# A change to a kernel

A Trainium2 kernel in raw Bass. Each change is traced through the code before it is run; then its result is given, and at the end why.

## The inputs

The reference program's inputs, by name, type and shape:

~~~text
x: float32 [16, 128, 256]
fside_S2_0: float32 [128]
ctx_2048: float32 [16, 128, 256]
L0_attn_W_Q: float32 [16, 256, 128]
L0_attn_b_Q: float32 [16, 128]
L0_attn_W_K: float32 [16, 256, 128]
L0_attn_b_K: float32 [16, 128]
L0_attn_W_V: float32 [16, 256, 128]
L0_attn_b_V: float32 [16, 128]
L0_attn_W_O: float32 [16, 128, 256]
L0_attn_b_O: float32 [256]
L0_xattn_k: float32 [16, 256]
L0_ffn_gate_w: float32 [16, 256]
L0_ffn_expert_gate_up: float32 [16, 352, 256]
L0_ffn_expert_down: float32 [16, 256, 176]
L0_ffn_shared_gate_up: float32 [1408, 256]
L0_ffn_shared_down: float32 [256, 704]
L0_ffn_shared_gate_vec: float32 [1, 256]
~~~

## The kernel

This version passes the check below. Parts that the changes do not touch are left out, as marked.

~~~python
import numpy as np
import concourse.bass as bass
from concourse import mybir
from contextlib import ExitStack
F32 = mybir.dt.float32
F32R = mybir.dt.float32r
ALU = mybir.AluOpType
ACT = mybir.ActivationFunctionType
AX = mybir.AxisListType
BATCH, SEQ, D = 16, 128, 256
HEADS, DH = 16, 128
PAIRS = HEADS // 2
GB = 4
GROUPS = BATCH // GB
# ... lines 15 to 23 left out
W_USES = [W_AT.count(i) for i in range(WRING)]
W_NTH = [W_AT[:p].count(W_AT[p]) for p in range(PAIRS)]
W_BEFORE = [max(q for q in range(p + PAIRS) if W_AT[q % PAIRS] == W_AT[p]) for p in range(PAIRS)]
RANKS = 8
FILTERS = SEQ // RANKS
EXPERTS, TOPK, INTER, SHARED = 16, 4, 176, 704
IREST = INTER - 128
SBLK = 2 * SHARED // 128
SCH = (SHARED + 127) // 128
SLAST = SHARED - 128 * (SCH - 1)
LG = EXPERTS + 2
TOKENS = BATCH * SEQ
SLOTS = (TOKENS * TOPK + EXPERTS * 127) // 128
EROWS = TOKENS + 128
ROWS = EXPERTS * EROWS + 128
PARTS = 4
XW = D + 2 * TOPK + 1
TOKEN_AT = D + 2 * TOPK
# ... lines 42 to 48 stand in the diff
TURNS = ((0, True), (1, True), (0, False), (2, True), (3, True), (1, False))
TURN_AT = (2, 2, 0, 1, 0, 1)
TURN_OF = {True: (0, 1, 3, 4), False: (2, 5)}
SHARED_OF = (0, 2, 1, 3)
SHARED_AT = (0, 1, 1, 0)
def gus_part(q):
    return slice(q * SBLK * 128 // PARTS, (q + 1) * SBLK * 128 // PARTS)
def gus_parts(i):
    return -(-min(2 * i + 2, SBLK) * PARTS // SBLK)
EARLY = EXPERTS // 2
PARTS_DOWN = EXPERTS // GB
def by_dma(t):
    return PAIRS <= t < PAIRS * GROUPS - 2
def dma_before(t):
    return min(max(t - PAIRS, 0), PAIRS * (GROUPS - 1) - 2)
def pe_before(t):
    return t - dma_before(t)
# ... lines 66 to 72 stand in the diff
U32 = mybir.dt.uint32
I32 = mybir.dt.int32
BF16 = mybir.dt.bfloat16
def decoder(nc, x_in, wqkv_in, bqk_in, bv_in, wo_in, bo_in, trig_in, mask_in, ident_in,
            ctx_in, ctxt_in, skip_in, toep_in, same_in, gate_in, gue_in, gus_in, down_in, down2_in, downs_in,
            count_in, route_in, out):
    rows_dram = nc.dram_tensor("xs", (ROWS, XW), F32, kind="Internal").ap()
    sums_dram = [nc.dram_tensor(f"sums{i}", (TOKENS + 128, D), F32, kind="Internal").ap() for i in range(SUMS)]
    w_dram = nc.dram_tensor("w_dram", (PAIRS, 2, 128, CH, PW), F32, kind="Internal").ap()
    wo_dram = nc.dram_tensor("wo_dram", (PAIRS, 2, 128, 2, D), F32, kind="Internal").ap()
    prob_dram = nc.dram_tensor("prob_dram", (2, 2, GB * SEQ * 2, SEQ), U16, kind="Internal").ap()
    with ExitStack() as ctx:
        def sb(name, shape, dt=F32, c=ctx):
            return c.enter_context(nc.sbuf_tensor(name, shape, dt))
        def bank(name):
            return ctx.enter_context(nc.psum_tensor(name, [128, 512], F32))
        def sem(name):
# ... lines 90 to 102 left out
        count = sb("count", [128, 2, 128], BF16)
# ... lines 104 to 115 left out
        found = sb("found", [128, SLOTS])
        token_at = sb("token_at", [128, SLOTS], U32)
# ... lines 118 to 135 left out
        before = sb("before", [128, EXPERTS])
# ... lines 137 to 140 left out
        tctx = ExitStack()
# ... lines 142 to 167 left out
        tctx.close()
# ... lines 169 to 174 left out
        wctx = ExitStack()
        sb("before_wo", [128, (CROSS_AT + 4 * GB * D) // 4], c=wctx)
        wo_raw = sb("wo_raw", [128, HEADS, D], c=wctx)
        wctx.close()
        xctx = ExitStack()
# ... lines 180 to 184 left out
        kctx = ExitStack()
        th_early = sb("th_early", [128, CH, GT], F32R, kctx)
        tl_early = sb("tl_early", [128, CH, GT], F32R, kctx)
        kctx.close()
# ... lines 189 to 195 left out
        xctx.close()
        ectx = ExitStack()
        gctx = ExitStack()
        gus_raw = sb("gus_raw", [128, CH, SBLK * 128], c=gctx)
        gctx.close()
        gus_lo = sb("gus_lo", [128, CH, SBLK * 128], F32R, ectx)
        gus_hi = sb("gus_hi", [128, CH, SBLK * 128], F32R, ectx)
        dns = sb("dns", [128, SCH, D], c=ectx)
# ... lines 204 to 207 left out
        gctx = ExitStack()
        ysb = [sb(f"ysb{i}", [128, D], c=gctx) for i in range(YBUFS)]
        eh = [sb(f"eh{i}", [128, 256], c=gctx) for i in range(2)]
        eht = [sb(f"eht{i}", [128, 128], c=gctx) for i in range(2)]
        rest_hi = [sb(f"rest_hi{i}", [128, 128], F32R, gctx) for i in range(2)]
        rest_lo = [sb(f"rest_lo{i}", [128, 128], F32R, gctx) for i in range(2)]
        gctx.close()
        th += [sb("th1", [128, CH, GT], F32R, ectx), th_early]
        tl += [sb("tl1", [128, CH, GT], F32R, ectx), tl_early]
        gctx = ExitStack()
        xe_all = sb("xe_all", [128, 4, XW], c=gctx)
        xe = [xe_all[:, i, :] for i in range(4)]
        gctx.close()
        xh = sb("xh", [128, GB, XW], c=ectx)
        gctx = ExitStack()
        xe_hi = [sb(f"xe_hi{i}", [128, CH, 128], F32R, gctx) for i in range(2)]
        xe_lo = [sb(f"xe_lo{i}", [128, CH, 128], F32R, gctx) for i in range(2)]
        gctx.close()
        again = sb("again", [128, GB, D], c=ectx)
        gctx = ExitStack()
# ... lines 228 to 236 stand in the diff
        ectx.close()
        x_in_sem = [sem(f"x_loaded{g}") for g in range(GROUPS)]
        x_half_sem = sem("x_half_loaded")
        ident_loaded = sem("ident_loaded")
        small_loaded = sem("small_loaded")
        wo_loaded = sem("wo_loaded")
        wo_hi_done = sem("wo_hi_done")
        wo_lo_done = sem("wo_lo_done")
        z_hi_done = sem("z_hi_done")
        z_lo_done = sem("z_lo_done")
        raw_loaded = [sem(f"raw_loaded{i}") for i in range(2)]
        w_stored = [sem(f"w_stored{i}") for i in range(WRING)]
        w_loaded = [sem(f"w_loaded{i}") for i in range(WRING)]
        w_hi_done = sem("w_hi_done")
        w_lo_done = sem("w_lo_done")
        stats_done = sem("stats_done")
# ... lines 253 to 331 left out
        hm_done = sem("hm_done")
# ... lines 333 to 339 left out
        eh_done = sem("eh_done")
        eht_ready = sem("eht_ready")
        eht_taken = sem("eht_taken")
        rest_hi_done = sem("rest_hi_done")
        rest_lo_done = sem("rest_lo_done")
# ... lines 345 to 348 left out
        comb_done = sem("comb_done")
# ... lines 350 to 352 left out
        y_stored = [sem(f"y_stored{i}") for i in range(SUMS)]
        diag_ready, spread, spread_taken, matched, id_ready = [sem(n) for n in ("diag_ready", "spread", "spread_taken", "matched", "id_ready")]
        ys_loaded = [[sem(f"ys_loaded{i}_{j}") for j in range(GROUPS)] for i in range(SUMS)]
# ... lines 356 to 367 left out
        def _(sp):
# ... lines 369 to 387 left out
            for p in range(PAIRS):
# ... lines 389 to 406 left out
                if p == 3:
# ... lines 408 to 413 left out
                    sp.dma_start(count[:], count_in).then_inc(consts_loaded, 16)
# ... lines 415 to 436 left out
            def prob_store(t, h):
                sp.wait_ge(planes_ready, 2 * dma_before(t) + h + 1)
                rows = prob_dram[t % 2, h].rearrange("(b q i) k -> q b i k", b=GB, i=2)
                sp.dma_start(rows, planes[h][:]).then_inc(prob_stored, 16)
# ... lines 441 to 447 left out
            for g in range(1, GROUPS):
                for p in range(PAIRS):
# ... lines 450 to 466 left out
                    if g == 1 and p >= PAIRS - SUMS:
                        rows = sums_dram[p - PAIRS + SUMS].rearrange("(n p) d -> p n d", p=128)
                        sp.dma_start(rows, zeros[:, 0:D].unsqueeze(1).to_broadcast([128, TOKENS // 128 + 1, D])).then_inc(sums_zero, 16)
# ... lines 470 to 485 left out
            sp.wait_ge(sums_zero, 16 * SUMS)
# ... lines 487 to 491 left out
            sp.dma_start(dne[:], down_in).then_inc(down_loaded, 16)
            sp.wait_ge(tails_ready, 1)
            for e in range(EXPERTS):
                tail = bass.ds(sp.value_load(tails[0:1, e:e + 1], min_val=0, max_val=ROWS - 128), 128)
                sp.dma_start(rows_dram[tail, :], rows_dram[EXPERTS * EROWS:ROWS, :]).then_inc(tails_filled, 16)
            sp.wait_ge(tails_filled, 16 * EXPERTS)
            for g in range(GROUPS):
                sp.wait_ge(scattered[g], 16 * GB * TOPK)
            sp.wait_ge(table_ready, 1)
            def slot_rows(s):
                return bass.ds(sp.value_load(table[1:2, s:s + 1], min_val=0, max_val=ROWS - 128), 128)
            def slot_load(s):
                sp.dma_start(xe[s % 4][:], rows_dram[slot_rows(s), :]).then_inc(xe_loaded[s % 4], 16)
            for s in range(4):
                slot_load(s)
            for s in range(SLOTS - 4):
# ... lines 508 to 518 stand in the diff
                for b in (GB * j, GB * j + 2):
                    if j == GROUPS - 1:
                        sp.wait_ge(acc_added, b + 2)
                    sp.dma_start(out[:, b:b + 2, :], x[:, b:b + 2, :]).then_inc(stored, 16)
            sp.wait_ge(stored, 16 * BATCH // 2)
        SMALL = 5 * 16
        @block.tensor
        def _(pe):
            pe.wait_ge(ident_loaded, 16)
            for _ in range(9):
                nc.tensor.matmul(banks[7][:, 0:128], ident[:], ident[:], start=True, stop=True)
            def product3(o, parts):
                n = len(parts)
                for i, (lh, ll, rh, rl) in enumerate(parts):
                    nc.tensor.matmul(o, lh, rh, start=(i == 0), stop=False)
                    nc.tensor.matmul(o, lh, rl, start=False, stop=False)
                    last = nc.tensor.matmul(o, ll, rh, start=False, stop=(i == n - 1))
# ... lines 536 to 561 left out
            def token_ranks(g, bank):
# ... lines 563 to 566 left out
                nc.tensor.matmul(o, count[:, 0, :], chosen[:].rearrange("p b e -> p (b e)"),
                                 start=True, stop=False)
                last = nc.tensor.matmul(o, count[:, 1, :],
                                        run[:, GB * g:GB * (g + 1), :].rearrange("p b e -> p (b e)"),
                                        start=False, stop=True)
                if g == GROUPS - 1:
                    last = nc.tensor.matmul(bank[:, 128:128 + EXPERTS], count[:, 1, :], run[:, BATCH, :],
                                            start=False, stop=True, skip_group_check=True)
                last.then_inc(rank_ready, 1)
            def product3_at(o, parts, at=0):
                n = len(parts)
                for i, (lh, ll, rh, rl) in enumerate(parts):
# ... lines 579 to 703 left out
                        pe.wait_ge(skip_taken, 2 * h + 3 - i)
                if h >= 0 and p >= 4 and i < 3:
                    pe.wait_ge(y_taken, FILTERS * h + 4 * (p - 4) + (1, 4, 3)[i])
            def shared_block(blk, o, q):
                f = slice(blk * 128, (blk + 1) * 128)
                return product3_at(o[:], [(gus_hi[:, c, f], gus_lo[:, c, f], th[q][:, c, :], tl[q][:, c, :])
                                       for c in range(CH)])
            def shared_gate(k, i):
                n, q = k * SCH + i, SHARED_AT[k]
                if k == 0:
                    pe.wait_ge(gus_lo_done, gus_parts(i))
                if n == 0:
                    pe.wait_ge(s_taken, 2 * PAIRS * GROUPS)
                if i == 0:
                    pe.wait_ge(tl_done, CH * ((2, 3, 5, 4)[k] + 1))
                if n > 1:
# ... lines 720 to 727 stand in the diff
                if n == 0:
# ... lines 729 to 737 stand in the diff
            def shared_up(k, i):
                shared_gate(k, i)
                if i < SCH - 1:
                    shared_rise(k, i)
            def step(g, p, live, first):
                s = g * PAIRS + p
                order = value_order(g, p, live)
                def project_values(half):
                    q = (p - 1) % PAIRS
                    pe.wait_ge(qk_used, s * 4 - 2 + half)
                    for b in range(2):
                        t = (2 * half + b) * SEQ
                        last = product3(v_bank[half][:, b * 256:(b + 1) * 256],
                                        [(xt_hi[:, c, t:t + SEQ], xt_lo[:, c, t:t + SEQ],
                                          w_hi[:, W_AT[q], c, VV:VV + 256], w_lo[:, W_AT[q], c, VV:VV + 256])
                                         for c in range(CH)])
# ... lines 754 to 816 left out
                if p == 1 and g == GROUPS:
                    shared_gate(0, 0)
                if live(1):
# ... lines 820 to 823 left out
                    for b in range(GB):
                        t = slice(b * SEQ, (b + 1) * SEQ)
                        for i in range(2):
                            for h in range(2):
                                rows = slice(64 * h, 64 * h + 64)
                                last = nc.tensor.matmul(score[h][:, t], rot[0][i][rows, t], rot[1][i][rows, t],
# ... lines 830 to 832 left out
                if by_pe:
# ... lines 834 to 836 left out
                    if p == 1 and g == GROUPS:
                        shared_rise(0, 0)
# ... lines 839 to 849 left out
                for i, col in enumerate((QE, QO, KE, KO)):
# ... lines 851 to 879 left out
                if p == 1 and g == GROUPS:
                    pe.wait_ge(tl_done, CH * 3)
                    token_turn(3)
                    shared_gate(0, 1)
            attention(step)
            def shared_down(k, i):
                n = k * SCH + i
                pe.wait_ge(hm_done, n + 1)
                if n == 0:
                    pe.wait_ge(down_loaded, 16)
                    pe.wait_ge(acc_taken, 2 * GROUPS)
                if i == 0 and k:
                    pe.wait_ge(acc_added, GB * k)
                if i == 0 and k == GROUPS - 1:
                    pe.wait_ge(ey_taken, SLOTS)
                for b in (0, 2, 1, 3):
                    rows = slice(0, 128)
                    if i == SCH - 1:
                        rows = slice(128 - SLAST, 128) if b < 2 else slice(0, SLAST)
                    last = nc.tensor.matmul(banks[6 + b // 2][:, (b % 2) * D:(b % 2 + 1) * D],
                                            hs[n % 2][rows, b * 128:(b + 1) * 128], dns[rows, i, :],
                                            start=(i == 0 and b % 2 == 0), stop=(i == SCH - 1), skip_group_check=True)
                last.then_inc(hm_used, 1)
# ... lines 903 to 910 left out
            def slot_up(s, e):
                pe.wait_ge(eh_lo_done, s + 1)
                if s >= 2:
                    pe.wait_ge(eh_done, s - 1)
# ... lines 915 to 919 left out
            def slot_turn(s):
                pe.wait_ge(eh_done, s + 1)
                if s >= 2:
                    pe.wait_ge(eht_taken, s - 1)
                    pe.wait_ge(rest_lo_done, s - 1)
# ... lines 925 to 927 left out
            def slot_down(s, e):
                pe.wait_ge(eht_taken, s + 1)
# ... lines 930 to 939 left out
                pe.wait_ge(rest_lo_done, s + 1)
                nc.tensor.matmul(o, rest_lo[s % 2][:], w2, start=False, stop=True).then_inc(ey_ready, 1)
            def slot_expert(s):
                return bass.ds(pe.value_load(table[0:1, s:s + 1], min_val=0, max_val=EXPERTS - 1), 1)
            def unit(k, i):
                shared_up(k, i)
                n = k * SCH + i - 1
                if n >= 0 and not (k == 2 and i == 0) and not (k == 3 and i == 0):
                    shared_down(n // SCH, n % SCH)
# ... lines 949 to 956 left out
            shared_rise(0, 1)
            token_logits(2, banks[0])
            shared_gate(0, 2)
            pe.wait_ge(logit_taken, 3)
            cross_turn_v(last)
            shared_rise(0, 2)
            shared_down(0, 0)
# ... lines 964 to 966 left out
            shared_down(0, 1)
            pe.wait_ge(skip_taken, 2 * GROUPS)
            conv(0, 3)
            unit(0, 3)
# ... lines 971 to 973 left out
            unit(0, 4)
            pe.wait_ge(rank_taken, 3)
            conv(5, 9)
            unit(0, 5)
            conv(9, 12)
            unit(1, 0)
            conv(12, FILTERS)
            unit(1, 1)
            pe.wait_ge(y_taken, FILTERS * GROUPS)
            cross_back(last)
            unit(1, 2)
            shared_up(1, 3)
            pe.wait_ge(back_added, 2 * GROUPS)
            token_turn(4)
            shared_down(1, 2)
            token_logits(last, banks[0])
            unit(1, 4)
            token_ranks(last, banks[1])
            unit(1, 5)
            pe.wait_ge(logit_taken, GROUPS)
            pe.wait_ge(cnt_taken, 1)
            token_turn(5)
            shared_down(1, SCH - 1)
            unit(2, 0)
            unit(2, 1)
            unit(2, 2)
            pe.wait_ge(slot_ready, 1)
            nc.tensor.transpose(banks[1][0:2, 256:384], slot[:], ident[:])
            pe.wait_ge(diag_ready, 1)
            nc.tensor.matmul(banks[1][:, 384:512], count[:, 1, :], diag[:], start=True, stop=True,
# ... lines 1004 to 1014 stand in the diff
            pe.wait_ge(dnp_hi_done, PARTS_DOWN)
            pe.wait_ge(dnp_lo_done, PARTS_DOWN)
            experts = [slot_expert(0), None, None, None]
            for s in range(SLOTS + 2):
                if s < SLOTS:
                    slot_up(s, experts[s % 4])
                if s + 1 < SLOTS:
                    experts[(s + 1) % 4] = slot_expert(s + 1)
                if s + 2 < SLOTS:
                    slot_transpose(s + 2)
# ... lines 1025 to 1038 stand in the diff
                act.wait_ge(raw_loaded[n % 2], 16 * (n // 2 + 1))
                p = n // CH
                if p >= WRING and n % CH == 0:
                    act.wait_ge(w_stored[W_AT[p]], 64 * W_NTH[p])
                    act.wait_ge(v_ready, 2 * (p - WRING) + 2)
                nc.scalar.copy(w_hi[:, W_AT[p], n % CH, :], raw[n % 2][:]).then_inc(w_hi_done, 1)
            def out_hi(q):
                if q == 0:
                    act.wait_ge(wo_loaded, 16)
                if q >= WRING:
                    act.wait_ge(w_stored[W_AT[q]], 64 * W_NTH[q])
                if q > WRING + 1:
                    act.wait_ge(wo_done, q - WRING - 1)
                r = wo_pair(q)
                nc.scalar.copy(wo_hi[:, W_AT[q]], wo_raw[:, 2 * r:2 * r + 2, :]).then_inc(wo_hi_done, 1)
            def route_exp(g):
                bs = slice(g * GB, (g + 1) * GB)
# ... lines 1056 to 1066 left out
            def shared_silu(k, i):
                n = k * SCH + i
                act.wait_ge(gate_ready, n + 1)
                if n > 1:
                    act.wait_ge(hm_done, n - 1)
                if i < SCH - 1:
                    nc.scalar.activation(sg[n % 2][:], banks[2 + shared_bank(k, i)][:], ACT.Silu).then_inc(sg_done, 1)
                else:
                    nc.scalar.activation(sg[n % 2][128 - SLAST:128, :], banks[2 + shared_bank(k, i)][0:SLAST, :],
                                         ACT.Silu).then_inc(sg_done, 1)
# ... lines 1077 to 1081 left out
            def tokens_high(n):
                for c in range(CH):
# ... lines 1084 to 1086 left out
                    if n == 4 and c == 0:
                        act.wait_ge(gate_ready, SCH)
                        act.wait_ge(logit_ready, 3)
                    if n == 5 and c == 0:
                        act.wait_ge(gate_ready, 2 * SCH)
# ... lines 1092 to 1112 left out
            def step(g, p, live, first):
# ... lines 1114 to 1162 left out
                elif live(2):
                    for i in range(4):
# ... lines 1165 to 1171 left out
                        if i == 3 and g == GROUPS and p == 1:
                            gus_high(3)
                            shared_silu(0, 0)
# ... lines 1175 to 1186 left out
                if g == GROUPS and p == 1:
                    tokens_high(3)
                    shared_silu(0, 1)
# ... lines 1190 to 1215 left out
            shared_silu(0, 2)
            take_turned(v_t, GROUPS - 1, vt_ready, vt_taken)
            shared_silu(0, 3)
            route_exp(2)
            shared_silu(0, 4)
            shared_silu(0, 5)
            shared_silu(1, 0)
            expert_high(0, 4)
            shared_silu(1, 1)
            expert_high(4, EARLY)
            root(BATCH - GB, BATCH)
            shared_silu(1, 2)
            shared_silu(1, 3)
            tokens_high(4)
            expert_high(EARLY, EARLY + 2)
            shared_silu(1, 4)
            route_exp(GROUPS - 1)
            expert_high(EARLY + 2, EARLY + 4)
            shared_silu(1, 5)
            tokens_high(5)
            expert_high(EARLY + 4, EXPERTS)
            def rest_high(part):
                e = slice(part * GB, (part + 1) * GB)
                if part == 0:
                    act.wait_ge(down_loaded, 3 * 16)
                    act.wait_ge(tt_ready, CH * len(TURNS))
                act.wait_ge(dnp_lo_done, part)
                nc.scalar.copy(again[0:64].bitcast(F32R), dnp[0:64, e].bitcast(F32))
                nc.scalar.copy(dnp[64:128, e], dnp[64:128, e].bitcast(F32)).then_inc(dnp_hi_done, 1)
            for i in range(SCH):
                shared_silu(2, i)
# ... lines 1247 to 1252 stand in the diff
                    act.wait_ge(eup_ready, s - 1)
                nc.scalar.copy(xe_hi[s % 2][:], banks[s % 2][:, 0:D].rearrange("p (c t) -> p c t", c=CH)).then_inc(eh_hi_done, 1)
# ... lines 1255 to 1261 stand in the diff
            def slot_turned_take(s):
                act.wait_ge(eht_ready, s + 1)
                if s >= 2:
                    act.wait_ge(ey_ready, s - 1)
                nc.scalar.copy(rest_hi[s % 2][:], banks[4 + s % 2][:, 128:256]).then_inc(rest_hi_done, 1)
                nc.scalar.copy(eht[s % 2][:], banks[4 + s % 2][:, 0:128]).then_inc(eht_taken, 1)
            slot_high(0)
            slot_high(1)
            for s in range(SLOTS + 1):
                if s < SLOTS:
                    slot_silu(s)
                if s + 2 < SLOTS:
# ... lines 1274 to 1280 stand in the diff
            nc.gpsimd.memset(zeros[:], 0.0).then_inc(zero_ready, 1)
            def z_low(s, h):
                pool.wait_ge(z_hi_done, s * 2 - 4 + h + 1)
                nc.gpsimd.tensor_tensor(z_lo[h][:], prob_t[h][:], z_hi[h][:].bitcast(F32),
                                        ALU.subtract).then_inc(z_lo_done, 1)
            def first_probs(s):
                pool.wait_ge(rtotal_ready, s * 2 - 1)
                nc.gpsimd.tensor_tensor(prob[0][:], prob[0][:],
                                        rtotal[:, 0, :].unsqueeze(2).to_broadcast([128, GB, SEQ]),
                                        ALU.mult).then_inc(prob_ready[0], 1)
                pool.wait_ge(prob_ready[0], s)
            def core_step(g, p, live, first):
                s = g * PAIRS + p
                late = by_dma(s - 2)
                if live(2):
                    z_low(s, 0)
                    if not late:
# ... lines 1298 to 1310 left out
                if p == 1 and live(0):
# ... lines 1312 to 1314 left out
                    nc.gpsimd.tensor_tensor(xg, xg, bo[:].unsqueeze(1).to_broadcast([128, GB, D]),
                                            ALU.add).then_inc(bo_added, 1)
                    pool.wait_ge(bo_added, g + 1)
            def pool_rot(m, s):
                nc.gpsimd.tensor_tensor(rot[m][1][:], turn[m][1], turn[m][2], ALU.add).then_inc(rot_pool, 1)
                pool.wait_ge(rot_pool, s * 2 + m + 1)
            def scatter(g, lo, hi):
                pool.wait_ge(dest_ready, g + 1)
                for n in range(lo, hi):
                    at = g * GB * TOPK + n
                    nc.gpsimd.indirect_dma_start(
                        rows_dram, bass.IndirectOffsetOnAxis(ap=dest[:, at:at + 1], axis=0), xh[:, n // TOPK, :], None
                    ).then_inc(scattered[g], 16)
            def cross_skip(h):
                for j in range(2):
                    pool.wait_ge(skip_taken, 2 * h + j + 1)
                    xs = x[:, h * GB + 2 * j:h * GB + 2 * j + 2, :]
                    nc.gpsimd.tensor_tensor(xs, xs, vcs[:, 2 * j:2 * j + 2, :], ALU.add).then_inc(skip_added, 1)
# ... lines 1333 to 1349 left out
                        cross_kv(g - 1, 4 * (p - 3) + f)
                    if p == 3:
                        cross_skip(g - 1)
                if g > 1 and live(0) and p >= 4:
                    scatter(g - 2, 4 * (p - 4), 4 * (p - 3))
            attention(step)
            last = GROUPS - 1
            for f in range(4):
                cross_kv(last, f)
            cross_skip(last)
            for f in range(4, POOL_KV):
                cross_kv(last, f)
                if f == 8:
                    scatter(2, 0, 4)
            scatter(2, 4, GB * TOPK)
            scatter(last, 0, GB * TOPK)
            pool.wait_ge(sums_zero, 16 * SUMS)
# ... lines 1367 to 1377 stand in the diff
            rounds = [0]
            def token_stats(lo, hi):
                token_moments(lo, hi)
                token_roots(lo, hi)
            def token_moments(lo, hi):
                k = rounds[0]
                rounds[0] += 1
                done = counts[0]
                for b in range(lo, hi):
                    if k < 2:
                        dve.wait_ge(x_half_sem if GB // 2 <= b < GB else x_in_sem[b // GB], 16)
                    nc.vector.bn_stats(stats[:, b, :], x[:, b, :]).then_inc(stats_done, 1)
                for b in range(lo, hi):
                    dve.wait_ge(stats_done, done + b - lo + 1)
                    last = nc.vector.bn_aggr(mv[:, b, :], stats[:, b, :])
                last.then_inc(stats_done, 1)
                counts[0] = done + hi - lo + 1
                dve.wait_ge(stats_done, counts[0])
                v, n = var[:, lo:hi], newton[:, lo:hi]
                nc.vector.tensor_scalar(v, mv[:, lo:hi, 1], EPS, None, ALU.add).then_inc(var_ready, 1)
                dve.wait_ge(var_ready, 2 * k + 1)
                nc.vector.reciprocal(n, v).then_inc(var_ready, 1)
            def token_roots(lo, hi):
# ... lines 1401 to 1407 left out
                nc.vector.tensor_scalar(n, n, -0.5, 1.5, ALU.mult, ALU.add).then_inc(newton_done, 1)
# ... lines 1409 to 1425 left out
            def step(g, p, live, first):
# ... lines 1427 to 1444 left out
                if live(1):
                    for h in range(2):
# ... lines 1447 to 1451 left out
                        nc.vector.scalar_tensor_tensor(
                            prob[h][:], score[h][:].rearrange("p (b t) -> p b t", b=GB), SCALE,
                            mask[:].unsqueeze(1).to_broadcast([128, GB, SEQ]), ALU.mult, ALU.add).then_inc(s_taken, 1)
# ... lines 1455 to 1460 left out
                for m in range(2):
                    t = turn[m]
                    if live(0):
                        for i in range(2):
# ... lines 1465 to 1468 left out
                            last = nc.vector.scalar_tensor_tensor(
                                turn_all[m][:, 2 * i:2 * i + 2, :], qk_bank[2 * m + i][:].unsqueeze(1).to_broadcast([128, 2, GT]),
                                bqk[:, p, 2 * m + i:2 * m + i + 1],
                                trig[:].rearrange("p a b t -> p a (b t)"), ALU.add, ALU.mult)
# ... lines 1473 to 1542 left out
            def cross_sum(h, f):
# ... lines 1544 to 1547 left out
                nc.vector.tensor_reduce(o_t[:, :, f * RANKS:(f + 1) * RANKS], zc[f % 2][:], AX.X, ALU.add).then_inc(o_ready, 1)
            def cross_add(h):
                dve.wait_ge(skip_added, 2 * (h + 1))
                for j in range(2):
                    dve.wait_ge(back_ready, 2 * h + j + 1)
                    xs = x[:, h * GB + 2 * j:h * GB + 2 * j + 2, :]
                    nc.vector.tensor_tensor(xs, banks[j][:].rearrange("p (b n) -> p b n", b=2), xs,
                                            ALU.add).then_inc(back_added, 1)
# ... lines 1556 to 1566 left out
            def logits_take(g, bank):
# ... lines 1568 to 1570 left out
                nc.vector.tensor_reduce(logit[:, bs, :], both, AX.X, ALU.add).then_inc(logit_taken, 1)
# ... lines 1572 to 1587 left out
            def route_flags(g):
# ... lines 1589 to 1591 left out
                with nc.allow_low_precision(reason="sums of four flags, of which one at most is set"):
                    stepped(nc.vector.tensor_reduce(chosen[:], h[:].rearrange("p b k e -> p b e k"), AX.X, ALU.add))
                for b in range(GB):
                    at = g * GB + b
                    last = nc.vector.tensor_tensor(run[:, at + 1, :], run[:, at, :], chosen[:, b, :], ALU.add)
# ... lines 1597 to 1605 left out
            def route_weights(g):
                bs = slice(g * GB, (g + 1) * GB)
                dve.wait_ge(exp_ready, g + 1)
                nc.vector.tensor_reduce(wsum[:, bs], expw[:, bs, 0:TOPK], AX.X, ALU.add)
                nc.vector.tensor_scalar(share[:, bs], expw[:, bs, TOPK], 1.0, None, ALU.add).then_inc(weight_step, 1)
# ... lines 1611 to 1618 left out
            def route_place(g, bank):
                dve.wait_ge(rank_ready, g + 1)
                nc.vector.tensor_tensor(pos[:], bank[:, 0:GB * EXPERTS].rearrange("p (b e) -> p b e", b=GB),
                                        ebase.unsqueeze(1).to_broadcast([128, GB, EXPERTS]), ALU.add).then_inc(rank_taken, 1)
                dve.wait_ge(rank_taken, g + 1)
            def route_dest(g):
                stepped(nc.vector.tensor_tensor(place[:], hit[g % 2][:], pos[:].unsqueeze(2).to_broadcast([128, GB, TOPK, EXPERTS]),
                                                ALU.mult))
                stepped(nc.vector.tensor_reduce(destf[:], place[:], AX.X, ALU.add))
# ... lines 1628 to 1630 left out
            def counts_take():
                nc.vector.tensor_copy(cnt[:], banks[1][:, 128:128 + EXPERTS]).then_inc(cnt_taken, 1)
                dve.wait_ge(cnt_taken, 1)
                stepped(nc.vector.tensor_tensor(ends[:], cnt[:], ebase, ALU.add))
                nc.vector.tensor_copy(tails[:], ends[:]).then_inc(tails_ready, 1)
            def slot_table():
# ... lines 1637 to 1641 left out
                stepped(nc.vector.tensor_reduce(ntile[:], m, AX.X, ALU.add))
                stepped(nc.vector.tensor_tensor(m, iota.unsqueeze(1).to_broadcast(wide), iota.unsqueeze(2).to_broadcast(wide), ALU.is_le))
                stepped(nc.vector.tensor_tensor(m, m, ntile[:].unsqueeze(1).to_broadcast(wide), ALU.mult))
                stepped(nc.vector.tensor_reduce(ends[:], m, AX.X, ALU.add))
                nc.vector.tensor_scalar(skipped[:], ntile[:], -128.0, float(EROWS), ALU.mult, ALU.add)
                stepped(nc.vector.tensor_scalar(before[:], ends[:], slot_n, None, ALU.is_le))
                stepped(nc.vector.tensor_tensor(skipped[:], skipped[:], before[:], ALU.mult))
                nc.vector.tensor_reduce(slot[:, 0:1], before[:], AX.X, ALU.add)
                stepped(nc.vector.tensor_reduce(slot[:, 1:2], skipped[:], AX.X, ALU.add))
                nc.vector.tensor_scalar(slot[:, 0:1], slot[:, 0:1], float(EXPERTS - 1), None, ALU.min)
                nc.vector.tensor_scalar(slot[:, 1:2], slot[:, 1:2], slot_row, float(EXPERTS * EROWS), ALU.add, ALU.min).then_inc(slot_ready, 1)
# ... lines 1653 to 1658 left out
            def shared_mult(k, i):
                n = k * SCH + i
                dve.wait_ge(sg_done, n + 1)
                if n > 1:
                    dve.wait_ge(hm_used, n - 1)
                if i < SCH - 1:
                    dve.wait_ge(upb_ready, k * (SCH - 1) + i + 1)
                    nc.vector.tensor_tensor(hs[n % 2][:], banks[4 + shared_bank(k, i)][:], sg[n % 2][:], ALU.mult).then_inc(hm_done, 1)
                else:
                    h = slice(128 - SLAST, 128)
                    for own, to in ((slice(0, GT // 2), h), (slice(GT // 2, GT), slice(0, SLAST))):
                        last = nc.vector.tensor_tensor(hs[n % 2][to, own], banks[2 + shared_bank(k, i)][h, own], sg[n % 2][h, own], ALU.mult)
                    last.then_inc(hm_done, 1)
            def shared_add(k):
                dve.wait_ge(hm_used, SCH * (k + 1))
                for b in range(GB):
                    t = SHARED_OF[k] * GB + b
                    nc.vector.scalar_tensor_tensor(x[:, t, :], banks[6 + b // 2][:, (b % 2) * D:(b % 2 + 1) * D],
                                                   share[:, t:t + 1], x[:, t, :], ALU.mult, ALU.add).then_inc(acc_added, 1)
# ... lines 1678 to 1699 left out
            def beside(g, p, live):
# ... lines 1701 to 1721 left out
                if g == GROUPS and p == 1:
# ... lines 1723 to 1725 left out
                    shared_mult(0, 0)
                    tokens_low(3)
                if p == 2 and h >= 0:
                    for i in range(2):
# ... lines 1730 to 1732 left out
                        nc.vector.tensor_tensor(xs, acc[i][:].rearrange("p (b n) -> p b n", b=2), xs,
                                                ALU.add).then_inc(acc_taken, 1)
# ... lines 1735 to 1779 left out
            shared_mult(0, 1)
# ... lines 1781 to 1785 left out
            shared_mult(0, 2)
# ... lines 1787 to 1790 left out
            shared_mult(0, 3)
# ... lines 1792 to 1795 left out
            shared_mult(0, 4)
            conv(5, 9)
            shared_mult(0, 5)
            conv(9, 12)
            shared_mult(1, 0)
# ... lines 1801 to 1803 left out
            shared_mult(1, 1)
# ... lines 1805 to 1808 left out
            shared_mult(1, 2)
            tokens_again(1)
            shared_mult(1, 3)
# ... lines 1812 to 1816 left out
            shared_mult(1, 4)
# ... lines 1818 to 1821 left out
            shared_mult(1, 5)
# ... lines 1823 to 1833 left out
            for i in range(SCH):
                shared_mult(2, i)
# ... lines 1836 to 1839 left out
                for _ in range(2):
                    if e < EXPERTS:
                        expert_low(e)
                        e += 1
                if i < PARTS_DOWN:
                    rest_low(i)
            def slot_low(s):
                dve.wait_ge(eh_hi_done, s + 1)
                if s >= 2:
                    dve.wait_ge(eup_ready, s - 1)
                nc.vector.tensor_tensor(xe_lo[s % 2][:], banks[s % 2][:, 0:D].rearrange("p (c t) -> p c t", c=CH),
                                        xe_hi[s % 2][:].bitcast(F32), ALU.subtract).then_inc(eh_lo_done, 1)
            def slot_mult(s):
                dve.wait_ge(es_done, s + 1)
                if s >= 2:
                    dve.wait_ge(eht_ready, s - 1)
                h, up = sg[(s + 1) % 2][:, 0:INTER], banks[2 + s % 2][:, INTER:2 * INTER]
                nc.vector.tensor_tensor(eh[s % 2][:, 0:INTER], up, h, ALU.mult)
                nc.vector.tensor_tensor(eh[s % 2][:, 192:192 + IREST], up[:, 128:INTER], h[:, 128:INTER], ALU.mult).then_inc(eh_done, 1)
# ... lines 1859 to 1865 stand in the diff
            def slot_rest(s):
                dve.wait_ge(eht_taken, s + 1)
                if s >= 2:
                    dve.wait_ge(ey_ready, s - 1)
                nc.vector.tensor_tensor(rest_lo[s % 2][64:128, :], banks[4 + s % 2][64:128, 128:256],
                                        rest_hi[s % 2][64:128, :].bitcast(F32), ALU.subtract).then_inc(rest_lo_done, 1)
            def slot_ids(s):
                dve.wait_ge(xe_loaded[s % 4], 16 * (s // 4 + 1))
                nc.vector.scalar_tensor_tensor(match[:, s % 2], xe[s % 4][:, D:D + TOPK], slot_e[:, s:s + 1],
                                               xe[s % 4][:, D + TOPK:TOKEN_AT], ALU.is_equal, ALU.mult).then_inc(matched, 1)
                nc.vector.tensor_scalar(token_at[:, s:s + 1], xe[s % 4][:, TOKEN_AT:TOKEN_AT + 1], FAR, spare_id,
# ... lines 1877 to 1882 stand in the diff
            slot_low(1)
            slot_ids(1)
            for i in range(2):
                nc.vector.memset(eh[i][:, INTER:192], 0.0)
                nc.vector.memset(eh[i][:, 192 + IREST:256], 0.0)
                nc.vector.memset(rest_lo[i][0:64, :].bitcast(F32), 0.0)
            shared_add(2)
            for s in range(SLOTS + 2):
                if s < SLOTS:
                    slot_mult(s)
                if s + 2 < SLOTS:
                    slot_low(s + 2)
                    slot_ids(s + 2)
                if s >= 2:
                    slot_out(s - 2)
                if 1 <= s <= SLOTS:
                    slot_rest(s - 1)
            def combine(nth, j):
                xj = x[:, GB * j:GB * (j + 1), :]
# ... lines 1902 to 1913 stand in the diff
            combine(SUMS - 1, 1)
            combine(SUMS - 1, 2)
_INS = ["x", "wqkv", "bqk", "bv", "wo", "bo", "trig", "mask", "ident", "ctx", "ctxt", "skip", "toep", "same", "gate",
        "gue", "gus", "down", "down2", "downs", "count", "route"]
def layouts(x, fside_S2_0, ctx_2048, L0_attn_W_Q, L0_attn_b_Q, L0_attn_W_K, L0_attn_b_K, L0_attn_W_V, L0_attn_b_V,
            L0_attn_W_O, L0_attn_b_O, L0_xattn_k, L0_ffn_gate_w, L0_ffn_expert_gate_up, L0_ffn_expert_down,
            L0_ffn_shared_gate_up, L0_ffn_shared_down, L0_ffn_shared_gate_vec):
    a = np.asarray
    def qk(w):
        return a(w).reshape(PAIRS, 2, CH, 128, 64, 2).transpose(0, 2, 3, 5, 1, 4).reshape(PAIRS, CH, 128, 256)
    wv = a(L0_attn_W_V).reshape(PAIRS, 2, CH, 128, DH).transpose(0, 2, 3, 1, 4).reshape(PAIRS, CH, 128, 256)
    wqkv = np.concatenate([qk(L0_attn_W_Q), qk(L0_attn_W_K), wv], axis=3)
    def bias(b):
        return a(b).reshape(PAIRS, 2, 64, 2).transpose(1, 2, 0, 3).reshape(128, PAIRS, 2)
    freqs = np.outer(np.arange(SEQ, dtype=np.float32),
                     (1.0 / np.float32(10000.0) ** (np.arange(0, DH, 2, dtype=np.float32) / DH)).astype(np.float32))
    gate = np.zeros((LG, D), np.float32)
    gate[:EXPERTS], gate[EXPERTS] = a(L0_ffn_gate_w), a(L0_ffn_shared_gate_vec)[0]
    sgu, full = a(L0_ffn_shared_gate_up), 128 * (SCH - 1)
    pairs = np.stack([sgu[:full].reshape(SCH - 1, 128, D), sgu[SHARED:SHARED + full].reshape(SCH - 1, 128, D)], 1)
# ... lines 1934 to 1938 left out
    downs = np.zeros((128, SCH, D), np.float32)
    downs[:, :SCH - 1] = sdn[:full].reshape(SCH - 1, 128, D).transpose(1, 0, 2)
    downs[:SLAST, SCH - 1] = downs[128 - SLAST:, SCH - 1] = sdn[full:]
# ... lines 1942 to 1946 left out
    count = np.stack([np.triu(np.ones((128, 128)), 1), np.ones((128, 128))], 1)
    return {
        "x": a(x).transpose(1, 0, 2),
        "wqkv": wqkv,
        "bqk": np.concatenate([bias(L0_attn_b_Q), bias(L0_attn_b_K)], axis=2),
# ... lines 1952 to 1968 left out
        "count": count.astype(mybir.dt.np(BF16)),
        "route": route.astype(np.float32),
    }
def kernel(**inputs):
# ... lines 1973 to 1977 left out
    for name in _INS:
        array = np.ascontiguousarray(laid_out[name])
        arrays[f"in_{name}"] = array
        args.append(nc.dram_tensor(f"in_{name}", array.shape, mybir.dt.from_np(array.dtype), kind="ExternalInput").ap())
# ... lines 1982 to 1985 left out
~~~

## The check

Each version is built for the chip and then run in the instruction-level simulator with its race detector on. The run must end, and the outputs must be finite and agree with the reference within bounds. A version can fail by a data race, a semaphore race, a deadlock, NaN or inf, wrong values, a read of memory that it has not written, or a refusal by the build. The simulator fills memory that was never written with NaN and refuses most reads of bytes that still belong to an earlier tile.

## Change 1, to the kernel above

~~~diff
--- before.py
+++ after.py
@@ -42,7 +42,14 @@
 FAR = 100000.0
 YBUFS = 3
 SUMS = 3
-LAST_SUMS = [(SLOTS + i) % SUMS for i in range(SUMS)]
+TWO_SUMS = 6
+SUM_AT = [s % SUMS for s in range(SLOTS - TWO_SUMS)]
+for _ in range(TWO_SUMS):
+    SUM_AT.append(SUM_AT[-2])
+SUM_NTH = [SUM_AT[:s].count(SUM_AT[s]) for s in range(SLOTS)]
+SUM_USES = [SUM_AT.count(i) for i in range(SUMS)]
+LAST_SUMS = sorted(range(SUMS), key=lambda i: max(s for s in range(SLOTS) if SUM_AT[s] == i))
+AHEAD = 2
 CROSS_AT = 130980
 POOL_KV = 12
 SUM_ORDER = (3, 0, 1, 2)
@@ -66,7 +73,7 @@
 def wo_pair(q):
     return (q - 2) % PAIRS
 def shared_bank(k, i):
-    return (i + (SLOTS if k == GROUPS - 1 else 0)) % 2
+    return (i + (SLOTS if k == GROUPS - 1 and i >= AHEAD else 0)) % 2
 def comb_at(nth, j):
     return GROUPS * nth + SUM_ORDER.index(j) + 1
 U16 = mybir.dt.uint16
@@ -228,9 +235,14 @@
         gue_raw = sb("gue_raw", [128, EXPERTS, CH, 2 * INTER], c=gctx)
         gctx.close()
         gctx = ExitStack()
-        ys = [sb(f"ys{j}", [128, SUMS, GB, D], c=gctx) for j in range(GROUPS)]
+        ys_first = [sb(f"ys_first{j}", [128, GB, D], c=gctx) for j in range(2)]
+        ys_late = [sb(f"ys{j}", [128, SUMS - 1, GB, D], c=gctx) for j in range(GROUPS)]
         gctx.close()
         gue_lo = sb("gue_lo", [128, EXPERTS, CH, 2 * INTER], F32R, ectx)
+        gctx = ExitStack()
+        ys_first += [sb(f"ys_first{j}", [128, GB, D], c=gctx) for j in range(2, GROUPS)]
+        gctx.close()
+        ys = [[ys_first[j][:], ys_late[j][:, 0], ys_late[j][:, 1]] for j in range(GROUPS)]
         gue_hi = sb("gue_hi", [128, EXPERTS, CH, 2 * INTER], F32R, ectx)
         dne = sb("dne", [128, EXPERTS, D], c=ectx)
         dnp = sb("dnp", [128, EXPERTS, D], F32R, ectx)
@@ -508,11 +520,11 @@
                 sp.wait_ge(et_ready, s + 1)
                 sp.wait_ge(id_ready, s + 1)
                 slot_load(s + 4)
-            for i in LAST_SUMS:
-                sp.wait_ge(y_stored[i], 16 * len(range(i, SLOTS, SUMS)))
+            for nth, i in enumerate(LAST_SUMS):
+                sp.wait_ge(y_stored[i], 16 * SUM_USES[i])
                 for j in SUM_ORDER:
                     rows = sums_dram[i][j * GT:(j + 1) * GT, :]
-                    sp.dma_start(ys[j][:, i], rows.rearrange("(b p) d -> p b d", b=GB)).then_inc(ys_loaded[i][j], 16)
+                    sp.dma_start(ys[j][nth], rows.rearrange("(b p) d -> p b d", b=GB)).then_inc(ys_loaded[i][j], 16)
             for j in (0, 3, 1, 2):
                 if j < GROUPS - 1:
                     sp.wait_ge(comb_done, comb_at(SUMS - 1, j))
@@ -720,8 +732,8 @@
                     pe.wait_ge(sg_done, n - 1)
                     if i == 1:
                         pe.wait_ge(hm_done, n - 1)
-                if k == GROUPS - 1 and i < 2:
-                    pe.wait_ge(eh_done, SLOTS - 1 + i)
+                if k == GROUPS - 1 and AHEAD <= i < AHEAD + 2:
+                    pe.wait_ge(eh_done, SLOTS - 1 + i - AHEAD)
                 shared_block(2 * i, banks[2 + shared_bank(k, i)], q).then_inc(gate_ready, 1)
             def shared_rise(k, i):
                 n, q = k * SCH + i, SHARED_AT[k]
@@ -729,9 +741,9 @@
                     pe.wait_ge(pt_taken, 2 * pe_before(PAIRS * GROUPS))
                 if n == 1:
                     pe.wait_ge(zt_taken, 2 * PAIRS * GROUPS)
-                if k == GROUPS - 1 and i < 2:
-                    pe.wait_ge(eht_taken, SLOTS - 1 + i)
-                    pe.wait_ge(rest_lo_done, SLOTS - 1 + i)
+                if k == GROUPS - 1 and AHEAD <= i < AHEAD + 2:
+                    pe.wait_ge(eht_taken, SLOTS - 1 + i - AHEAD)
+                    pe.wait_ge(rest_lo_done, SLOTS - 1 + i - AHEAD)
                 elif n > 1:
                     pe.wait_ge(hm_done, n - 1)
                 shared_block(2 * i + 1, banks[4 + shared_bank(k, i)], q).then_inc(upb_ready, 1)
@@ -1004,11 +1016,14 @@
                              skip_group_check=True).then_inc(spread, 1)
             for i in range(3, SCH):
                 unit(2, i)
+            shared_up(GROUPS - 1, 0)
+            shared_down(2, SCH - 1)
+            shared_up(GROUPS - 1, 1)
             pe.wait_ge(table_ready, 1)
             pe.wait_ge(spread_taken, 1)
             slot_transpose(0)
             slot_transpose(1)
-            shared_down(2, SCH - 1)
+            pe.wait_ge(hm_done, 3 * SCH + AHEAD)
             pe.wait_ge(gue_hi_done, EXPERTS)
             pe.wait_ge(gue_lo_done, EXPERTS)
             pe.wait_ge(down_loaded, 3 * 16)
@@ -1025,14 +1040,16 @@
                 if s >= 2:
                     slot_down(s - 2, experts[(s - 2) % 4])
                 if s == SLOTS:
-                    shared_gate(GROUPS - 1, 0)
+                    shared_gate(GROUPS - 1, AHEAD)
                 if 1 <= s <= SLOTS:
                     slot_turn(s - 1)
                 if s == SLOTS:
-                    shared_rise(GROUPS - 1, 0)
-            for i in range(1, SCH):
-                unit(GROUPS - 1, i)
-            shared_down(GROUPS - 1, SCH - 1)
+                    shared_rise(GROUPS - 1, AHEAD)
+            for i in range(AHEAD + 1, SCH):
+                shared_down(GROUPS - 1, i - AHEAD - 1)
+                shared_up(GROUPS - 1, i)
+            for i in range(SCH - AHEAD - 1, SCH):
+                shared_down(GROUPS - 1, i)
         @block.scalar
         def _(act):
             def split_hi(n):
@@ -1247,6 +1264,8 @@
                 if i < PARTS_DOWN:
                     rest_high(i)
             act.wait_ge(dnp_lo_done, PARTS_DOWN)
+            for i in range(AHEAD):
+                shared_silu(GROUPS - 1, i)
             def slot_high(s):
                 act.wait_ge(et_ready, s + 1)
                 if s >= 2:
@@ -1255,7 +1274,7 @@
             def slot_silu(s):
                 act.wait_ge(eup_ready, s + 1)
                 if s < 2:
-                    act.wait_ge(hm_done, 3 * SCH)
+                    act.wait_ge(hm_done, 3 * SCH + AHEAD)
                 else:
                     act.wait_ge(eh_done, s - 1)
                 nc.scalar.activation(sg[(s + 1) % 2][:, 0:INTER], banks[2 + s % 2][:, 0:INTER], ACT.Silu).then_inc(es_done, 1)
@@ -1274,7 +1293,7 @@
                     slot_high(s + 2)
                 if s >= 1:
                     slot_turned_take(s - 1)
-            for i in range(SCH):
+            for i in range(AHEAD, SCH):
                 shared_silu(GROUPS - 1, i)
         @block.gpsimd
         def _(pool):
@@ -1367,11 +1386,11 @@
             for s in range(SLOTS):
                 pool.wait_ge(id_ready, s + 1)
                 pool.wait_ge(ey_taken, s + 1)
-                if s >= SUMS:
-                    pool.wait_ge(y_stored[s % SUMS], 16 * (s // SUMS))
+                if SUM_NTH[s]:
+                    pool.wait_ge(y_stored[SUM_AT[s]], 16 * SUM_NTH[s])
                 nc.gpsimd.indirect_dma_start(
-                    sums_dram[s % SUMS], bass.IndirectOffsetOnAxis(ap=token_at[:, s:s + 1], axis=0), ysb[s % YBUFS][:], None,
-                    compute_op=ALU.add).then_inc(y_stored[s % SUMS], 16)
+                    sums_dram[SUM_AT[s]], bass.IndirectOffsetOnAxis(ap=token_at[:, s:s + 1], axis=0), ysb[s % YBUFS][:], None,
+                    compute_op=ALU.add).then_inc(y_stored[SUM_AT[s]], 16)
         @block.vector
         def _(dve):
             counts = [0]
@@ -1859,7 +1878,7 @@
             def slot_out(s):
                 dve.wait_ge(ey_ready, s + 1)
                 if s >= YBUFS:
-                    dve.wait_ge(y_stored[(s - YBUFS) % SUMS], 16 * ((s - YBUFS) // SUMS + 1))
+                    dve.wait_ge(y_stored[SUM_AT[s - YBUFS]], 16 * (SUM_NTH[s - YBUFS] + 1))
                 dve.wait_ge(id_ready, s + 1)
                 nc.vector.tensor_scalar(ysb[s % YBUFS][:], banks[6 + s % 2][:, 0:D], found[:, s:s + 1], None,
                                         ALU.mult).then_inc(ey_taken, 1)
@@ -1877,6 +1896,8 @@
                                         ALU.add, ALU.min)
                 dve.wait_ge(matched, s + 1)
                 nc.vector.tensor_reduce(found[:, s:s + 1], match[:, s % 2], AX.X, ALU.add).then_inc(id_ready, 1)
+            for i in range(AHEAD):
+                shared_mult(GROUPS - 1, i)
             dve.wait_ge(spread_taken, 1)
             slot_low(0)
             slot_ids(0)
@@ -1902,12 +1923,12 @@
                 dve.wait_ge(ys_loaded[LAST_SUMS[nth]][j], 16)
                 if nth:
                     dve.wait_ge(comb_done, comb_at(nth - 1, j))
-                nc.vector.tensor_tensor(xj, xj, ys[j][:, LAST_SUMS[nth]], ALU.add).then_inc(comb_done, 1)
+                nc.vector.tensor_tensor(xj, xj, ys[j][nth], ALU.add).then_inc(comb_done, 1)
             dve.wait_ge(acc_added, GB * (GROUPS - 1))
-            for i in range(SCH):
+            for i in range(AHEAD, SCH):
                 shared_mult(GROUPS - 1, i)
-                for nth, j in {1: ((0, 3), (0, 0)), 2: ((0, 1), (0, 2), (1, 3)), 3: ((1, 0), (1, 1), (1, 2)),
-                               4: ((2, 3),), 5: ((2, 0),)}.get(i, ()):
+                for nth, j in {2: ((0, 3), (0, 0)), 3: ((0, 1), (0, 2)), 4: ((1, 3), (1, 0), (1, 1)),
+                               5: ((1, 2), (2, 3), (2, 0))}[i]:
                     combine(nth, j)
             dve.wait_ge(comb_done, comb_at(SUMS - 1, GROUPS - 1))
             shared_add(GROUPS - 1)
~~~

### Trace

Step 1. Hunks in order.
- Constants: `TWO_SUMS`, `SUM_AT`, `SUM_NTH`, `SUM_USES`, sorted `LAST_SUMS` and `AHEAD = 2`, which reassign slots to the three sum tensors.
- `shared_bank`: the SLOTS parity shift for k = 3 applies only from i = 2.
- `ys` is split into `ys_first[0..3]` and `ys_late[0..3]`, overlaid on `gue_lo` and `gue_hi`.
- SP: the waits on `y_stored` and the loads into `ys[j][nth]`.
- PE `shared_gate`, `shared_rise`: the waits on slots move from i < 2 to i = 2, 3.
- PE order: shared (3,0) and (3,1) go before the slots, with an added `hm_done` 20 wait; the tail is rewritten.
- ACT: two early silus, `slot_silu` gate raised to 20, tail from i = 2.
- Pool and `slot_out`: sum indices come from the tables.
- DVE: two early `shared_mult`, `combine` operand and schedule.

Step 2. Tables. SLOTS = (8192 + 2032)//128 = 79. The first 73 entries are s % 3, so SUM_AT[71] = 2 and SUM_AT[72] = 0. Appending `SUM_AT[-2]` gives 73..78 = 2,0,2,0,2,0. Uses are sum 0: 28, sum 1: 24, sum 2: 27, total 79. The last uses are 78, 70 and 77, so LAST_SUMS = [1, 2, 0].

Step 3. Can two accumulating scatters into one sum overlap, or can `y_stored` be met by the wrong increment? Slot 0 has NTH 0 and skips the wait. Slot 73 has SUM_AT 2 and NTH 24 (2..71), and waits for 384, which is slot 71's completion. Slot 78 has NTH 27 on sum 0 and waits for 432, met by slot 76. Each sum therefore has one scatter in flight, and every threshold belongs to one DMA. The Trainium skill's DMA page asks for exactly such a semaphore wait between accumulates to the same bytes. For `ysb`, `slot_out(76)` waits `y_stored[2]` at 16·25, which is slot 73, the previous user of ysb[1]. `slot_out(75)` waits sum 0 at 16·25, which is slot 72. No overlap remains.

Step 4. Where does `ys` lie? `ys_first` 0 and 1 take 4096 bytes each from the start of the old `gue_raw`, which is also the start of `gue_lo`; `ys_late` follows at 8192..40960. `gue_lo` is 16·2·352·4 = 45056 bytes, so all of this stays inside it. `ys_first` 2 and 3 are opened after `gue_lo` and closed before `gue_hi`, so they cover gue_hi bytes 0..8192. Nothing grows. Each view is [128, 4, 256], matching `rows.rearrange("(b p) d -> p b d", b=GB)`.

Step 5. Does the first load destroy expert weights still in use? It waits only `y_stored[1]` at 16·24, slot 70. That chain is scatter 70, `ey_taken`, `ey_ready`, `slot_down(70)`; PE issues `slot_up(72)` before `slot_down(70)`, and matmuls complete in program order by the Trainium skill's tensor engine page. Slots 73..78 may still read weights. The overwritten bytes are expert rows of 2·352·4 = 2816 bytes: 8192 bytes touch experts 0, 1 and 2 of each tensor. Slot s belongs to the number of experts whose cumulative `ends` are ≤ s. A token picks an expert at most once, so an expert has at most 2048 rows, 16 tiles, and experts 0..2 end by slot 48. Slots from 73 on read experts 3..15. The addresses are disjoint, and earlier reads of experts 0..2 are ordered by the chain. A detector taking a register slice as the whole tensor would object; the printed `tails` DMAs, sixteen register-addressed writes within `rows_dram` issued with no waits between them, suggest real addresses are used, though for DRAM.

Step 6. The second load, nth = 1, waits sum 2 at 16·27, slot 77; `slot_up(78)` was issued before `slot_down(76)`, so the weights of every slot are consumed. The third waits slot 78. `ys_late` is thereby ordered after every `gue_lo` read.

Step 7. Early shared blocks, PE. Gate (3,0): n = 18, bank 2, waits `sg_done` 17, the silu of (2,4), bank 2's last reader. Rise (3,0): bank 4, takes the `elif`, `hm_done` 17, which is (2,4). Gate (3,1): bank 3, held by (2,5), whose partitions 64 to 127 DVE reads; the waits are `sg_done` 18 and `hm_done` 18. Rise (3,1): bank 5, `hm_done` 18. Its tokens are q = SHARED_AT[3] = 0 after `tl_done` CH·5, the turn `(3, True)` at place 0. The eh and ysb buffers lie under th1, not th[0].

Step 8. Is there a cycle there? PE: up(3,0), down(2,5) needing `hm_done` 18, up(3,1), then the table. DVE mult n = 18 needs `hm_used` 17 from down(2,4), already issued; n = 19 needs `hm_used` 18 from down(2,5), before up(3,1). `upb_ready` is 16 and 17 after 15 earlier rises. ACT silus need `hm_done` 17 and 18. PE's `hm_done` 20 is therefore reachable. The producers of `table_ready` and `spread_taken` are left out; the spread matmul on PE precedes all of this, and the early blocks do not wait on them.

Step 9. Slots beginning: `slot_up(0)` writes bank 2 after PE's `hm_done` 20, which implies both silus and both mults are finished, freeing banks 2..5. `slot_silu` 0 and 1 also wait 20 before overwriting `sg`. hs[0] and hs[1] now live through the slots; no printed slot line names `hs`, whose allocation is left out.

Step 10. The tail. Gate (3,2): shared_bank = 81 % 2 = 1, bank 3, used by slot 77; it waits `eh_done` 78. Rise (3,2): bank 5, `eht_taken` and `rest_lo_done` 78, slot 77. Gate and rise (3,3): banks 2 and 4, counts 79, slot 78. Silu n = 20 writes sg[0], which slot 77 used; the gate's `eh_done` 78 passes through `gate_ready` 21. Silu n = 21 and sg[1] follow from 79.

Step 11. Tail trips. i = 3: down(3,0) waits `ey_taken` 79 and `acc_added` 12, then up(3,3). i = 4: down(3,1), then rise (3,4) waits `hm_done` 21; mult (3,2) needs `hm_used` 19 from down(3,0). i = 5: down(3,2), gate (3,5) waits `sg_done` 22. The last loop is down 3, 4, 5, with `hm_done` 22, 23, 24; mult (3,5) needs `hm_used` 22 from down(3,3). Every dependency points backwards.

Step 12. Combine order runs (0,3),(0,0),(0,1),(0,2),(1,3),(1,0),(1,1),(1,2),(2,3),(2,0),(2,1),(2,2), equal to comb_at 1..12. The dict has keys 2..5 for range(2, 6). `comb_done` 9 precedes `shared_add(3)`; SP's stores wait 10, 11, 12 and `acc_added` 14, 16. SP's loads wait on nothing that DVE does after its slots, so the blocking combines get their data.

Step 13. Weighing. No fault was found. The riskiest access is the load of `ys_first` over experts 0..2 while slots 73 and later run; it is closed by `sp.wait_ge(y_stored[i], 16 * SUM_USES[i])` together with the 48-tile bound. What remains is how the detector treats register-addressed weights, and the unseen `hs` placement. The forecast is a pass, with a data race as the residual risk.

Verdict before the run: it passes the check (chance of passing: 83 in 100).

### Result

The version passed the check. It also gave the right result on a Trainium2 chip.

## Why change 1 passed

A near version failed with a data race:

~~~text
RaceCondition: Single-core race (core 0)
WRITE(ys3) without proper synchronization with prior op READ(gue_lo) which is PE instruction #4847, but this WRITE is only synchronized with PE instructions through #4817. The current op is SDMA packets on HWDGE queue of SP (qSPDynamicHW) engines 0,1,2,3,4,5,6,7,8,9,10,11,12,13,14,15 (#372 on engine 0).
Prior Instruction I-11202 :  PE Matmult out=[dt.float32@bank3_set:[[512, 128], [1, 352]]] in=[dt.float32r@gue_lo_set:R[PE_tmp_11200][[11264, 128], [1, 352]], dt.float32r@xe_hi1_set:[[256, 128], [1, 128]]] start_tensor_calc=False stop_tensor_calc=False tile_size=(128, 128) tile_position=(0, 0) 
[cut]
~~~

From that version to this one:

~~~diff
--- before.py
+++ after.py
@@ -236,7 +236,12 @@
         gctx.close()
         gctx = ExitStack()
-        ys = [sb(f"ys{j}", [128, SUMS, GB, D], c=gctx) for j in range(GROUPS)]
+        ys_first = [sb(f"ys_first{j}", [128, GB, D], c=gctx) for j in range(2)]
+        ys_late = [sb(f"ys{j}", [128, SUMS - 1, GB, D], c=gctx) for j in range(GROUPS)]
         gctx.close()
         gue_lo = sb("gue_lo", [128, EXPERTS, CH, 2 * INTER], F32R, ectx)
+        gctx = ExitStack()
+        ys_first += [sb(f"ys_first{j}", [128, GB, D], c=gctx) for j in range(2, GROUPS)]
+        gctx.close()
+        ys = [[ys_first[j][:], ys_late[j][:, 0], ys_late[j][:, 1]] for j in range(GROUPS)]
         gue_hi = sb("gue_hi", [128, EXPERTS, CH, 2 * INTER], F32R, ectx)
         dne = sb("dne", [128, EXPERTS, D], c=ectx)
@@ -516,9 +521,9 @@
                 sp.wait_ge(id_ready, s + 1)
                 slot_load(s + 4)
-            for i in LAST_SUMS:
+            for nth, i in enumerate(LAST_SUMS):
                 sp.wait_ge(y_stored[i], 16 * SUM_USES[i])
                 for j in SUM_ORDER:
                     rows = sums_dram[i][j * GT:(j + 1) * GT, :]
-                    sp.dma_start(ys[j][:, i], rows.rearrange("(b p) d -> p b d", b=GB)).then_inc(ys_loaded[i][j], 16)
+                    sp.dma_start(ys[j][nth], rows.rearrange("(b p) d -> p b d", b=GB)).then_inc(ys_loaded[i][j], 16)
             for j in (0, 3, 1, 2):
                 if j < GROUPS - 1:
@@ -1919,5 +1924,5 @@
                 if nth:
                     dve.wait_ge(comb_done, comb_at(nth - 1, j))
-                nc.vector.tensor_tensor(xj, xj, ys[j][:, LAST_SUMS[nth]], ALU.add).then_inc(comb_done, 1)
+                nc.vector.tensor_tensor(xj, xj, ys[j][nth], ALU.add).then_inc(comb_done, 1)
             dve.wait_ge(acc_added, GB * (GROUPS - 1))
             for i in range(AHEAD, SCH):
~~~

The first load waits only for `y_stored[1]` at 16·24, the scatter of slot 70. PE has issued `slot_up(72)` by then, but slots 73 to 78 may still read expert weights. What keeps the load safe is placement: `ys[j][nth]` with nth = 0 is `ys_first[j]`, at bytes 0..8192 of `gue_lo` and of `gue_hi`. An expert row there is 2816 bytes, so these are experts 0, 1 and 2. An expert has at most 2048 rows, 16 tiles, so experts 0..2 end by slot 48. `ys_late` is loaded only after slot 77 or 78.

In the near version `ys[j][:, i]` placed the first load (sum 1, j = 3) at 36864 + 4096 = 40960..45056 of `gue_lo`, part of expert 14 and all of 15. Its message names `WRITE(ys3)` against a PE read of `gue_lo` through a register, #4847, with the write ordered only through #4817. The read uses `xe_hi1` and bank 3, so an odd slot after 72.

The rule comes from the code and the message: a wait on slot 70's scatter orders the weight reads only through slot 72, so the bytes must be ones that slots from 73 on do not read. The new version also gave the right result on the chip; the near version on a chip is not run.

The trace in hindsight. The forecast was right. Step 5 decided it: slot 70's wait, 2816 bytes per expert and the 48-slot bound make the early load disjoint from slots 73 on. One detail of step 7 is inexact, without consequence: with GT = 512 and CH = 2, `th1` takes 4096 bytes, so `ysb` and `eh[0]` lie under `th1`, but `eh[1]` lies under `tl1`. Recounted: 79 slots, uses 28, 24 and 27, `LAST_SUMS` [1, 2, 0], `ys_late` at 8192..40960, `hm_done` 20, and `comb_at` 1 to 12. Step 5's doubt that the detector takes a register slice "as the whole tensor" is settled by the pass: a whole-tensor reading would have raised the same race here; its argument from `tails` was a guess. Steps 8 and 9 rest partly on left-out lines (the producers of `table_ready` and `spread_taken`, the allocation of `hs`), and step 7 on the left-out first element of `th`.

To carry over. When a result buffer overlays weights that are read by a register index, and its load waits for less than the last use, count which expert rows its bytes cover and the last slot that can read them.
